# A change to a kernel

A Trainium2 kernel in raw Bass for eight cores. Each change is traced through the code before it is run; then its result is given, and at the end why.

## The inputs

From the reference program:

~~~python
kernel_name = 'mk_prb_d1_jaxref_1024_5dbbf7'
~~~

The reference program's inputs, by name, type and shape, before any split over the cores:

~~~text
L0_attn_x: float32 [32, 2048, 1024]
L0_attn_w_in: float32 [3072, 1024]
L0_attn_w_out: float32 [1024, 1024]
L0_ffn_weight_q: int8 [1024, 1024]
L0_ffn_weight_scale: float32 [1024]
L0_ffn_bias: float32 [1024]
~~~

## The kernel

This version passes the check below.

~~~python
import numpy as np
import ml_dtypes
import concourse.bass as bass
import concourse.mybir as mybir
from concourse.bass_utils import run_bass_kernel_spmd
from contextlib import ExitStack
F32 = mybir.dt.float32
BF16 = mybir.dt.bfloat16
I8 = mybir.dt.int8
U32 = mybir.dt.uint32
ALU = mybir.AluOpType
AF = mybir.ActivationFunctionType
AX = mybir.AxisListType.X
BF = ml_dtypes.bfloat16
H = 16
E = 1024
TOK = 512
NCORES = 8
SEQ = 2048
SLOPES = [2.0 ** (-(h + 1) * 8.0 / H) for h in range(H)]
MAGIC = 12582912.0
SCALE = 0.125
NE = 7
CENTER = 32.0
NPB = 5
PAIR2 = 3
NXR = 3
ENGS = ("sync", "tensor", "vector", "scalar", "gpsimd")
SEM_OF = {"tensor": "T", "vector": "V", "scalar": "S", "gpsimd": "G"}
TILES = [4, 0, 1, 2, 3]
STEPS = 5
SLOTS = 8
PER_BLOCK = STEPS * SLOTS
PLAN = [
    [("V", 0, 1), ("V", 0, 2), ("V", 0, 3), ("K", 2, 0), ("Q", 2, 0)],
    [("V", 1, 0), ("F", 0, 0), ("P", 0, 0), ("K", 3, 0), ("Q", 3, 0)],
    [("V", 1, 1), ("F", 0, 1), ("P", 0, 1), ("K", 4, 0), ("Q", 4, 0)],
    [("V", 1, 2), ("F", 1, 0), ("P", 1, 0), ("K", 5, 0), ("Q", 5, 0)],
    [("V", 1, 3), ("F", 1, 1), ("P", 1, 1), ("K", 6, 0), ("Q", 6, 0)],
    [("F", 2, 0), ("F", 2, 1), ("P", 2, 0), ("K", 7, 0), ("Q", 7, 0)],
    [("P", 2, 1), ("F", 3, 0), ("P", 3, 0), ("F", 3, 1), ("P", 3, 1)],
    [("K+", 0, 0), ("Q+", 0, 0), ("K+", 1, 0), ("Q+", 1, 0), ("V+", 0, 0)],
]
XN_LOAD = {(0, 0): 0, (1, 0): 1, (2, 0): 2, (3, 0): 3}
XN_STAT = {(1, 1): 0, (2, 1): 1, (3, 1): 2, (4, 1): 3}
XN_NORM = {(1, 2): 0, (2, 2): 1, (3, 2): 2, (4, 2): 3}
XN_AMAX = {(1, 4): 0, (2, 4): 1, (3, 4): 2, (4, 4): 3}
XN_TURN = {(6, 0): 0, (6, 1): 1, (6, 2): 2, (6, 3): 3}
XN_TURN_DMA = (5, 4)
XN_SCALES = (5, 0)
XR_LOAD_OWN = {(5, 0): 0, (7, 0): 1, (7, 3): 2}
XQ_MAKE_OWN = {(7, 1): 0}
XQ_TURN_OWN = {(7, 3): 0}
XR_LOAD = {(3, 0): 3}
XQ_MAKE = {(0, 2): 1, (1, 3): 2, (3, 2): 3}
XB_MAKE = {(0, 1): 0, (2, 3): 1, (4, 3): 2, (5, 2): 3}
XQ_TURN = {(0, 4): 1, (2, 3): 2, (4, 3): 3}
FROWS_AT = (2, 0)
LAST_SLOT = [("FO", 0, 0), ("FO", 0, 1), ("FO", 1, 0), ("FO", 1, 1), ("FO", 2, 0)]
END_PLAN = {(0, 0): ("F", 2, 1), (0, 2): ("F", 3, 0), (0, 3): ("F", 3, 1), (0, 4): ("P", 0, 0),
            (1, 0): ("P", 0, 1), (1, 1): ("P", 1, 0), (1, 2): ("P", 1, 1), (1, 3): ("P", 2, 0),
            (1, 4): ("P", 2, 1), (2, 0): ("P", 3, 0), (2, 1): ("P", 3, 1)}
LAST_LOAD = {(0, 1): 0, (0, 2): 1, (5, 0): 2, (6, 3): 3}
LAST_MAKE = {(4, 4): 0, (5, 3): 1, (6, 4): 2, (7, 2): 3}
LAST_TURN = {(5, 2): 0, (6, 3): 1, (7, 2): 2, (7, 4): 3}
LAST_BIAS = {(5, 2): 0, (6, 1): 1, (7, 1): 2}
END_BIAS = (0, 0)
FIRST_STAT = {(1, 0): 0, (1, 1): 1, (1, 2): 2, (1, 3): 3}
FIRST_AMAX = {(2, 0): 0, (2, 1): 1, (2, 2): 2, (2, 3): 3}
def _split3(x):
    out = []
    rest = np.asarray(x, np.float64)
    for _ in range(3):
        part = rest.astype(np.float32).astype(BF)
        out.append(part)
        rest = rest - part.astype(np.float64)
    return out
def _host_constants():
    c = {}
    c["ident"] = np.eye(128, dtype=BF)
    jj = np.arange(128)[None, :]
    pp = np.arange(128)[:, None]
    tri = np.zeros((128, 256), BF)
    tri[:, 0:128] = np.where(jj > pp, 0.0, 1.0).astype(BF)
    tri[:, 128:256] = np.where(jj < pp, 0.0, 1.0).astype(BF)
    c["tri"] = tri
    pos = np.arange(512, dtype=np.float64)
    er = np.zeros((2, NE, 2, PAIR2, 512), BF)
    for h in range(2 * PAIR2):
        s8 = 8.0 * SLOPES[h]
        keys = _split3(-s8 * (pos + CENTER + 256.0))
        for slot in range(2):
            sign = 1.0 if slot == 0 else -1.0
            off = _split3(np.full(512, sign * s8 * 256.0))
            rows = [np.full(512, s8).astype(BF)] + keys + off
            for r in range(NE):
                er[h % 2, r, slot, h // 2] = rows[r]
    c["erows"] = er.reshape(2, NE, 2 * PAIR2 * 512)
    kb = np.zeros((128, H - 2 * PAIR2, 8), np.float32)
    for h in range(2 * PAIR2, H):
        for chunk in range(8):
            kb[:, h - 2 * PAIR2, chunk] = SLOPES[h] * (256.0 - 128 * chunk - np.arange(128))
    c["kbias"] = kb.reshape(128, (H - 2 * PAIR2) * 8)
    one = np.ones(512, BF)
    q = pos.astype(np.float32).astype(BF)
    fr = np.zeros((3, NE, 2, 512), BF)
    for v, (qrow, sign) in enumerate([(np.zeros(512, BF), 1.0), (q, -1.0), (q, 1.0)]):
        rows = [qrow] + [one] * 3 + [(one * BF(sign)).astype(BF)] * 3
        for r in range(NE):
            fr[v, r, :] = rows[r][None, :]
    c["frows"] = fr.reshape(3, NE, 1024)
    return c
class Prog:
    def __init__(self, sem_names):
        self.ops = {e: [] for e in ENGS}
        self.cnt = {s: 0 for s in sem_names}
    def op(self, eng, fn, waits=(), inc=True):
        sem = SEM_OF[eng] if inc else None
        self.ops[eng].append((fn, list(waits), sem, 1))
        if sem is None:
            return None
        self.cnt[sem] += 1
        return (sem, self.cnt[sem])
    def dma(self, eng, dst, src, sem, waits=()):
        self.ops[eng].append((lambda e, d=dst, s=src: e.dma_start(out=d, in_=s), list(waits), sem, 16))
        self.cnt[sem] += 16
        return (sem, self.cnt[sem])
    def turn(self, dst, src, sem, waits=()):
        self.ops["sync"].append((lambda e, d=dst, s=src: e.dma_start_transpose(d, s), list(waits), sem, 16))
        self.cnt[sem] += 16
        return (sem, self.cnt[sem])
    def emit(self, block, sems):
        for eng_name in ENGS:
            ops_list = self.ops[eng_name]
            deco = {"sync": block.sync, "tensor": block.tensor, "vector": block.vector,
                    "scalar": block.scalar, "gpsimd": block.gpsimd}[eng_name]
            def body(eng, ops_list=ops_list):
                seen = {}
                for fn, waits, sem, amt in ops_list:
                    for (s, v) in waits:
                        if v > seen.get(s, 0):
                            eng.wait_ge(sems[s], v)
                            seen[s] = v
                    inst = fn(eng)
                    if sem is not None:
                        inst.then_inc(sems[sem], amt)
            deco(body)
def build_nc(n_seq=4, n_blk=4):
    nc = bass.Bass("TRN2", target_bir_lowering=False)
    NT = n_seq * n_blk
    def dram(name, shape, dt, kind="ExternalInput"):
        return nc.dram_tensor(name, shape, dt, kind=kind).ap()
    xh = dram("x", [NT * TOK, E], F32)
    outh = dram("out", [NT * TOK, E], F32, "ExternalOutput")
    w2h = dram("w2", [16, 128, 1024], F32)
    wvh = dram("wv", [2, 128, 4096], F32)
    wouth = dram("wout", [128, 8192], F32)
    wqh = dram("wq", [128, 8192], I8)
    wsbh = dram("wsb", [128, 1024], F32)
    biasbh = dram("biasb", [128, 1024], BF16)
    identh = dram("ident", [128, 128], BF16)
    trih = dram("tri", [128, 256], BF16)
    erowh = dram("erows", [2, NE, 2 * PAIR2 * 512], BF16)
    kbiash = dram("kbias", [128, (H - 2 * PAIR2) * 8], F32)
    frowh = dram("frows", [3, NE, 1024], BF16)
    w2bf = dram("w2bf", [16, 128, 1024], BF16, "Internal")
    with ExitStack() as ctx:
        def sb(name, shape, dt):
            return ctx.enter_context(nc.sbuf_tensor(name, shape, dt))
        wv_sb = sb("wv_sb", [128, 2 * 8 * 512], BF16)
        wout_sb = sb("wout_sb", [128, 8 * 1024], BF16)
        wq_sb = sb("wq_sb", [128, 8 * 1024], BF16)
        wqk = [sb(f"wqk{i}", [128, 1024], BF16) for i in range(4)]
        wsb_sb = sb("wsb_sb", [128, 1024], F32)
        biasb_sb = sb("biasb_sb", [128, 1024], BF16)
        ident_sb = sb("ident_sb", [128, 128], BF16)
        tri_sb = sb("tri_sb", [128, 256], BF16)
        xpre = [sb(f"xpre{i}", [128, 1024], F32) for i in range(2)]
        xn = [sb(f"xn{i}", [128, 1024], BF16) for i in range(4)]
        xres = [sb(f"xres{i}", [128, 1024], F32) for i in range(3)]
        xqt = sb("xqt", [128, 512], F32)
        xq = sb("xq", [128, 1024], BF16)
        xqfm = [sb(f"xqfm{i}", [128, 1024], BF16) for i in range(2)]
        xnfm = sb("xnfm", [128, 8 * 512], BF16)
        qa = sb("qa", [128, 4 * 512], BF16)
        qb = sb("qb", [128, 4 * 512], BF16)
        ka = sb("ka", [128, 2 * PAIR2 * 512], BF16)
        kb = sb("kb", [128, 2 * PAIR2 * 512], BF16)
        k2 = sb("k2", [128, 2 * (8 - PAIR2) * 512], BF16)
        q2 = sb("q2", [128, 2 * 512], BF16)
        kbias_sb = sb("kbias_sb", [128, (H - 2 * PAIR2) * 8], F32)
        vst = sb("vst", [128, 2 * 4 * 8 * 192], BF16)
        pbuf = [sb(f"p{i}", [128, 1024], BF16) for i in range(NPB)]
        ofm = [sb(f"ofm{i}", [128, 8 * 512], BF16) for i in range(2)]
        rbuf = sb("r", [128, 512], F32)
        ubuf = [sb(f"u{i}", [128, 512], F32) for i in range(4)]
        small = sb("small", [128, 122], F32)
        small_at = 0
        def cut(n, w):
            nonlocal small_at
            o = small_at
            small_at += n * w
            return [small[:, o + i * w:o + (i + 1) * w] for i in range(n)]
        stbn = cut(4, 12)
        mv = cut(4, 2)
        veps = cut(4, 1)
        negm = cut(3, 4)
        rstd = cut(3, 4)
        amx = cut(2, 4)
        xs = cut(3, 4)
        rxs = cut(1, 4)[0]
        alpha = cut(3, 4)
        mhalf = cut(1, 1)[0]
        def ps(name, cols):
            return ctx.enter_context(nc.psum_tensor(name, [128, cols], F32))
        sc = [ps(f"sc{i}", 1024) for i in range(2)]
        oa = ps("oa", 512)
        ob = ps("ob", 512)
        dn = [ps(f"dn{i}", 512) for i in range(2)]
        dma_sems = (["TN", "TQ0", "TQ1", "C", "CK", "CI", "CW", "CB", "XS2", "XS3", "WV0", "WV1", "WO", "WQ", "EA", "EB", "FA", "FB"]
                    + [f"W{i}" for i in range(4)] + [f"WG{i}" for i in range(4)] + [f"WS{i}" for i in range(4)]
                    + [f"XP{i}" for i in range(2)] + [f"XR{i}" for i in range(NXR)]
                    + [f"ST{i}" for i in range(8)])
        sem_names = ["T", "V", "S", "G"] + dma_sems
        sems = {s: ctx.enter_context(nc.semaphore(s)) for s in sem_names}
        P = Prog(sem_names)
        def kslot(h, slot, c0, w):
            t = ka if h % 2 == 0 else kb
            o = (slot * PAIR2 + h // 2) * 512 + c0
            return t[:, o:o + w]
        def k2slot(p, slot):
            o = (slot * (8 - PAIR2) + p - PAIR2) * 512
            return k2[:, o:o + 512]
        def q2tile(p):
            return q2[:, 512 * (p % 2):512 * (p % 2) + 512]
        def qtile(h, buf, c0, w):
            t = qa if h % 2 == 0 else qb
            return t[:, buf * 512 + c0:buf * 512 + c0 + w]
        def vlhs(h, slot, tc):
            o = ((slot * 4 + tc) * 8 + h // 2) * 192
            return vst[:, o:o + 128] if h % 2 == 0 else vst[:, o + 64:o + 192]
        def vdst(slot, tc, half):
            o = ((slot * 4 + tc) * 8 + half * 4) * 192
            v = vst[:, o:o + 768].rearrange("p (a c) -> p a c", a=4)
            first = v[:, :, 0:64]
            second = v[:, :, 128:192]
            return first, second
        def rows_of(t, tc):
            r = t * TOK + tc * 128
            return slice(r, r + 128)
        dn_free = [[], []]
        dn_next = 0
        sc_free = [[], []]
        o_free = []
        p_free = [[] for _ in range(NPB)]
        r_free = []
        u_free = [[] for _ in range(8)]
        wqk_free = [[] for _ in range(4)]
        wqk_ready = {}
        w2bf_done = {}
        k_done = {}
        q_done = {}
        v_done = {}
        k_seen = {}
        q_seen = {}
        v_seen = {}
        f_ready = {}
        ofm_done = {}
        ofm_free = [[], []]
        xnfm_ready = {}
        xnfm_free = []
        xpre_ready = {}
        xpre_free = [[], []]
        xn_ready = {}
        xn_free = [[] for _ in range(4)]
        xres_ready = {}
        xres_free = [[] for _ in range(NXR)]
        xb_ready = {}
        xq_ready = {}
        xq_free = []
        xqt_free = []
        xqfm_ready = {}
        xqfm_free = [[], []]
        stats = {}
        u_ready = {}
        sc_done = {}
        exp_done = {}
        mask_done = {}
        pv_plan = {}
        den_plan = {}
        norm_plan = {}
        after = []
        last_adds = []
        def xsrc(t, tc):
            return xpre[tc % 2] if t > 0 or tc < 2 else xres[tc - 2]
        ci_tok = P.dma("sync", ident_sb[:, :], identh, "CI")
        for tc in range(4):
            xpre_ready[(0, tc)] = P.dma("sync", xsrc(0, tc)[:, :], xh[rows_of(0, tc), :],
                                        f"XP{tc}" if tc < 2 else f"XS{tc}")
        z = []
        for t_, r0, r1 in [(ka, 64, 128), (kb, 0, 64)]:
            z.append(P.op("scalar", lambda e, a=t_, r0=r0, r1=r1: e.memzero(a[r0:r1, :])))
        for t_, r0, r1 in [(qa, 64, 128), (qb, 0, 64)]:
            z.append(P.op("scalar", lambda e, a=t_, r0=r0, r1=r1: e.memzero(a[r0:r1, :])))
        e_tok = [P.dma("sync", ka[64:64 + NE, :], erowh[0], "EA", waits=[z[0]]),
                 P.dma("sync", kb[0:NE, :], erowh[1], "EB", waits=[z[1]])]
        def load_frows(buf, variant, waits):
            a = P.dma("sync", qa[64:64 + NE, buf * 512:buf * 512 + 1024], frowh[variant], "FA", waits=waits)
            b = P.dma("sync", qb[0:NE, buf * 512:buf * 512 + 1024], frowh[variant], "FB")
            return [a, b]
        f_odd = load_frows(2, 2, [z[2], z[3]])
        f_even = load_frows(0, 0, f_odd)
        for buf in range(2):
            f_ready[buf] = f_even
            f_ready[2 + buf] = f_odd
        c_tok = P.dma("sync", tri_sb[:, :], trih, "C")
        kb_tok = P.dma("sync", kbias_sb[:, :], kbiash, "CK")
        late_c = {}
        def load_late_constants():
            late_c["wsb"] = P.dma("sync", wsb_sb[:, :], wsbh, "CW")
            late_c["biasb"] = P.dma("sync", biasb_sb[:, :], biasbh, "CB")
        QK = [(k, p) for p in range(8) for k in ("K", "Q")]
        def fc_of(seq):
            kind, p = QK[seq % 16]
            return 8 + p if kind == "K" else p
        def load_wqk(seq):
            if seq >= 16 * NT:
                return
            i = seq % 4
            if seq < 16:
                waits = wqk_free[i] + ([w2bf_done[seq - 4]] if seq >= 4 else [])
                wqk_ready[seq] = P.dma("gpsimd", wqk[i][:, :], w2h[fc_of(seq)], f"WG{i}", waits=waits)
                w2bf_done[seq] = P.dma("sync", w2bf[fc_of(seq)], wqk[i][:, :], f"WS{i}",
                                       waits=[wqk_ready[seq]])
            else:
                waits = list(wqk_free[i])
                if seq < 32:
                    waits += [w2bf_done[seq - 16], w2bf_done[12 + i]]
                wqk_ready[seq] = P.dma("sync", wqk[i][:, :], w2bf[fc_of(seq)], f"W{i}", waits=waits)
        g_half = P.op("gpsimd", lambda e: e.memset(mhalf[:, :], -0.5))
        for seq in range(4):
            i = seq
            wqk_ready[seq] = P.dma("gpsimd", wqk[i][:, :], w2h[fc_of(seq)], f"WG{i}")
        wv_tok = []
        ones_tok = []
        late_w = {}
        def load_wv0():
            wv_tok.append(P.dma("gpsimd", wv_sb[:, 0:4096], wvh[0], "WV0"))
        def set_ones():
            vones = vst[:, :].rearrange("p (a c) -> p a c", c=192)[:, :, 64:128]
            ones_tok.append(P.op("gpsimd", lambda e: e.memset(vones, 1.0)))
        def load_late_weights():
            wv_tok.append(P.dma("gpsimd", wv_sb[:, 4096:8192], wvh[1], "WV1"))
        def load_late_weights2():
            late_w["wq"] = P.dma("gpsimd", wq_sb[:, :], wqh, "WQ")
            late_w["wout"] = P.dma("gpsimd", wout_sb[:, :], wouth, "WO")
        for seq in range(4):
            w2bf_done[seq] = P.dma("sync", w2bf[fc_of(seq)], wqk[seq][:, :], f"WS{seq}",
                                   waits=[wqk_ready[seq]])
        def xn_load(t, tc):
            if (t, tc) not in xpre_ready:
                i = tc % 2
                xpre_ready[(t, tc)] = P.dma("sync", xpre[i][:, :], xh[rows_of(t, tc), :], f"XP{i}",
                                            waits=xpre_free[i])
        def xn_stat(t, tc):
            i, g = tc % 4, t % 3
            x = xsrc(t, tc)
            P.op("vector", lambda e: e.bn_stats(out=stbn[i][:, 0:6], in_=x[:, 0:512]),
                 waits=[xpre_ready[(t, tc)]], inc=False)
            v = P.op("vector", lambda e: e.bn_stats(out=stbn[i][:, 6:12], in_=x[:, 512:1024]))
            v = P.op("vector", lambda e: e.bn_aggr(out=mv[i][:, :], in_=stbn[i][:, :]), waits=[v])
            n = P.op("gpsimd", lambda e: e.tensor_scalar(
                out=negm[g][:, tc:tc + 1], in0=mv[i][:, 0:1], scalar1=-1.0, scalar2=0.0,
                op0=ALU.mult, op1=ALU.add), waits=[v])
            d = P.op("gpsimd", lambda e: e.tensor_scalar(
                out=x[:, :], in0=x[:, :], scalar1=negm[g][:, tc:tc + 1], scalar2=1.0,
                op0=ALU.add, op1=ALU.mult), waits=[n])
            stats[("d", t, tc)] = d
            ve = P.op("gpsimd", lambda e: e.tensor_scalar(
                out=veps[i][:, :], in0=mv[i][:, 1:2], scalar1=1e-5, scalar2=1.0,
                op0=ALU.add, op1=ALU.mult))
            stats[("rstd", t, tc)] = P.op("gpsimd", lambda e: e.tensor_tensor(
                out=rstd[g][:, tc:tc + 1], in0=veps[i][:, :], in1=mhalf[:, :], op=ALU.pow),
                waits=[ve, g_half])
        def xn_norm(t, tc):
            i, g = tc % 4, t % 3
            x = xsrc(t, tc)
            tok = P.op("gpsimd", lambda e: e.tensor_scalar(
                out=xn[tc][:, :], in0=x[:, :], scalar1=rstd[g][:, tc:tc + 1], scalar2=1.0,
                op0=ALU.mult, op1=ALU.mult),
                waits=[stats[("rstd", t, tc)], stats[("d", t, tc)]] + xn_free[tc])
            xn_ready[(t, tc)] = tok
        def xn_amax(t, tc):
            i, g = tc % 4, t % 3
            x = xsrc(t, tc)
            tok = P.op("vector", lambda e: e.tensor_reduce(
                out=amx[t % 2][:, tc:tc + 1], in_=x[:, :], axis=AX, op=ALU.max,
                apply_absolute_value=True), waits=[stats[("d", t, tc)]])
            if t == 0 and tc >= 2:
                xres_free[tc - 2][:] = [tok, xn_ready[(t, tc)]]
            else:
                xpre_free[tc % 2][:] = [tok, xn_ready[(t, tc)]]
            stats[("amx", t, tc)] = tok
        def xn_scales(t):
            g = t % 3
            v = P.op("vector", lambda e: e.tensor_tensor(
                out=rxs[:, :], in0=amx[t % 2][:, :], in1=rstd[g][:, :], op=ALU.mult),
                waits=[stats[("rstd", t, 3)], stats[("amx", t, 3)]])
            v = P.op("vector", lambda e: e.tensor_scalar(
                out=xs[g][:, :], in0=rxs[:, :], scalar1=1e-6, scalar2=1.0 / 127.0,
                op0=ALU.max, op1=ALU.mult), waits=[v])
            v = P.op("vector", lambda e: e.reciprocal(out=rxs[:, :], in_=xs[g][:, :]), waits=[v])
            v = P.op("vector", lambda e: e.tensor_tensor(
                out=alpha[g][:, :], in0=rxs[:, :], in1=rstd[g][:, :], op=ALU.mult), waits=[v])
            stats[("alpha", t)] = v
        def turn(src, ready):
            nonlocal dn_next
            b = dn_next % 2
            dn_next += 1
            bank = dn[b][:, :].bitcast(BF16)
            tok = None
            for ec in range(8):
                tok = P.op("tensor", lambda e, ec=ec: e.transpose(
                    bank[:, 128 * ec:128 * (ec + 1)], src[:, 128 * ec:128 * (ec + 1)], ident_sb[:, :]),
                    waits=(ready + [ci_tok] + dn_free[b]) if ec == 0 else (), inc=(ec == 7))
            return b, bank, tok
        def xn_turn_dma(t):
            for tc in range(4):
                dst = xnfm[:, :].rearrange("p (a b) -> p a b", b=512)[:, :, 128 * tc:128 * (tc + 1)]
                tok = P.turn(dst, xn[tc][:, :], "TN", [xn_ready[(t, tc)]] + xnfm_free)
            for tc in range(4):
                xn_free[tc] = [tok]
            xnfm_ready[t] = tok
        def xn_turn(t, tc):
            b, bank, tok = turn(xn[tc], [xn_ready[(t, tc)]])
            xn_free[tc] = [tok]
            def evac():
                dst = xnfm[:, :].rearrange("p (a b) -> p a b", b=512)[:, :, 128 * tc:128 * (tc + 1)]
                s = P.op("scalar", lambda e: e.copy(out=dst, in_=bank.rearrange("p (a b) -> p a b", a=8)),
                         waits=[tok] + xnfm_free)
                dn_free[b] = [s]
                xnfm_ready[t] = s
            after.append(evac)
        def xres_of(t, tc):
            if t == NT - 1 and tc < 2:
                return xpre[tc], xpre_free[tc], f"XP{tc}"
            i = (4 * t + (tc - 2 if t == NT - 1 else tc)) % NXR
            return xres[i], xres_free[i], f"XR{i}"
        def xr_load(t, tc):
            buf, free, sem = xres_of(t, tc)
            xres_ready[(t, tc)] = P.dma("sync", buf[:, :], xh[rows_of(t, tc), :], sem, waits=free)
        def xq_make(t, tc):
            buf, g = xres_of(t, tc)[0], t % 3
            for hf in range(2):
                cols = slice(512 * hf, 512 * hf + 512)
                a = P.op("gpsimd", lambda e, cols=cols: e.tensor_scalar(
                    out=xqt[:, :], in0=buf[:, cols], scalar1=negm[g][:, tc:tc + 1],
                    scalar2=alpha[g][:, tc:tc + 1], op0=ALU.add, op1=ALU.mult),
                    waits=[xres_ready[(t, tc)], stats[("alpha", t)]] + xqt_free)
                v = P.op("gpsimd", lambda e: e.tensor_scalar(
                    out=xqt[:, :], in0=xqt[:, :], scalar1=1.0, scalar2=MAGIC,
                    op0=ALU.mult, op1=ALU.add), waits=[a])
                v = P.op("gpsimd", lambda e, cols=cols: e.tensor_scalar(
                    out=xq[:, cols], in0=xqt[:, :], scalar1=1.0, scalar2=-MAGIC,
                    op0=ALU.mult, op1=ALU.add), waits=[v] + xq_free)
                xqt_free[:] = [v]
            xq_ready[(t, tc)] = v
            stats[("taken", t, tc)] = a
        def xq_bias(t, tc):
            buf = xres_of(t, tc)[0]
            for q in range(4):
                cols = slice(256 * q, 256 * q + 256)
                xb_ready[(t, tc)] = P.op("gpsimd", lambda e, cols=cols: e.tensor_tensor(
                    out=buf[:, cols], in0=buf[:, cols], in1=biasb_sb[:, cols], op=ALU.add),
                    waits=[late_c["biasb"], stats[("taken", t, tc)]])
        def xq_turn(t, tc):
            dst = xqfm[tc % 2][:, :].rearrange("p (a b) -> p a b", a=8)
            tok = P.turn(dst, xq[:, :], f"TQ{tc % 2}", [xq_ready[(t, tc)]] + xqfm_free[tc % 2])
            xq_free[:] = [tok]
            xqfm_ready[(t, tc)] = tok
        def group(n, lhs, rhs, waits):
            nonlocal dn_next
            b = dn_next % 2
            dn_next += 1
            tok = None
            for k in range(n):
                tok = P.op("tensor", lambda e, k=k: e.matmul(
                    out=dn[b][:, :], lhsT=lhs(k), rhs=rhs(k), start=(k == 0), stop=(k == n - 1)),
                    waits=(waits + dn_free[b]) if k == 0 else (), inc=(k == n - 1))
            return b, tok
        def group_kq(kind, t, p):
            seq = 16 * t + QK.index((kind, p))
            i = seq % 4
            b, tok = group(8, lambda k: wqk[i][:, 128 * k:128 * (k + 1)],
                           lambda k: xnfm[:, 512 * k:512 * (k + 1)],
                           [wqk_ready[seq], xnfm_ready[t]])
            wqk_free[i] = [tok]
            xnfm_free[:] = [tok]
            load_wqk(seq + 4)
            def evac():
                if p >= PAIR2:
                    if kind == "K":
                        dst, old = k2slot(p, t % 2), k_seen.get((t % 2, p), [])
                    else:
                        dst, old = q2tile(p), q_seen.get(("q2", p % 2), [])
                    v = P.op("vector", lambda e: e.tensor_copy(out=dst, in_=dn[b][:, :]), waits=[tok] + old)
                    dn_free[b] = [v]
                    (k_done if kind == "K" else q_done)[(t, p)] = [v]
                    return
                if kind == "K":
                    o = ((t % 2) * PAIR2 + p) * 512
                    da, db = ka[0:64, o:o + 512], kb[64:128, o:o + 512]
                    old = k_seen.get((t % 2, p), [])
                else:
                    buf = 2 * (t % 2) + p % 2
                    da, db = qa[0:64, buf * 512:buf * 512 + 512], qb[64:128, buf * 512:buf * 512 + 512]
                    old = q_seen.get(buf, [])
                s = P.op("scalar", lambda e: e.copy(out=da, in_=dn[b][0:64, :]), waits=[tok] + old)
                v = P.op("vector", lambda e: e.tensor_copy(out=db, in_=dn[b][64:128, :]), waits=[tok] + old)
                dn_free[b] = [s, v]
                (k_done if kind == "K" else q_done)[(t, p)] = [s, v]
            after.append(evac)
        def group_v(t, half, tc):
            b, tok = group(8, lambda k: xnfm[:, 512 * k + 128 * tc:512 * k + 128 * (tc + 1)],
                           lambda k: wv_sb[:, 4096 * half + 512 * k:4096 * half + 512 * (k + 1)],
                           [wv_tok[half], xnfm_ready[t]])
            xnfm_free[:] = [tok]
            def evac():
                first, second = vdst(t % 2, tc, half)
                src = dn[b][:, :].rearrange("p (a h d) -> p a h d", a=4, h=2)
                old = v_seen.get((t % 2, half), [])
                s = P.op("scalar", lambda e: e.copy(out=first, in_=src[:, :, 0, :]), waits=[tok] + old)
                s2 = P.op("scalar", lambda e: e.copy(out=second, in_=src[:, :, 1, :]))
                dn_free[b] = [s2]
                v_done[(t, half)] = s2
            after.append(evac)
        def u_of(t, tc, half):
            i = 2 * tc + half
            if t == NT - 1 and tc >= 2:
                return i, xn[i - 4][:, :].bitcast(F32)
            return i % 4, ubuf[i % 4][:, :]
        def group_f(t, tc, half):
            b, tok = group(8, lambda k: xqfm[tc % 2][:, 128 * k:128 * (k + 1)],
                           lambda k: wq_sb[:, 1024 * k + 512 * half:1024 * k + 512 * (half + 1)],
                           [xqfm_ready[(t, tc)], late_w["wq"]])
            xqfm_free[tc % 2] = [tok]
            ui, u = u_of(t, tc, half)
            g = t % 3
            cols = slice(512 * half, 512 * half + 512)
            def evac():
                v = P.op("vector", lambda e: e.scalar_tensor_tensor(
                    out=u[:, :], in0=dn[b][:, :], scalar=xs[g][:, tc:tc + 1],
                    in1=wsb_sb[:, cols], op0=ALU.mult, op1=ALU.mult),
                    waits=(xn_free[ui - 4] if ui >= 4 else []) + [tok, late_c["wsb"]] + u_free[ui])
                dn_free[b] = [v]
                u_ready[(t, tc, half)] = v
                if t == NT - 1:
                    last_adds.append((t, tc, half))
            after.append(evac)
        def add_rows(t, tc, half, ready):
            _, u = u_of(t, tc, half)
            buf, free, _ = xres_of(t, tc)
            for q in range(2):
                a = P.op("gpsimd", lambda e, q=q: e.tensor_tensor(
                    out=u[:, 256 * q:256 * q + 256], in0=u[:, 256 * q:256 * q + 256],
                    in1=buf[:, 512 * half + 256 * q:512 * half + 256 * q + 256], op=ALU.add),
                    waits=[ready, xb_ready[(t, tc)]])
            free[:] = [a]
            return a
        def group_p(t, tc, half):
            of = ofm[t % 2]
            b, tok = group(8, lambda k: of[:, 512 * k + 128 * tc:512 * k + 128 * (tc + 1)],
                           lambda k: wout_sb[:, 1024 * k + 512 * half:1024 * k + 512 * (half + 1)],
                           [ofm_done[(t, 7)], late_w["wout"]])
            ofm_free[t % 2] = [tok]
            ui, u = u_of(t, tc, half)
            cols = slice(512 * half, 512 * half + 512)
            def evac():
                v = P.op("vector", lambda e: e.tensor_tensor(
                    out=u[:, :], in0=dn[b][:, :], in1=u[:, :], op=ALU.add),
                    waits=[tok, u_ready[(t, tc, half)]])
                dn_free[b] = [v]
                a = v if t == NT - 1 else add_rows(t, tc, half, v)
                st = P.dma("sync", outh[rows_of(t, tc), 512 * half:512 * half + 512], u[:, :],
                           f"ST{ui}", waits=[a])
                u_free[ui] = [st]
            after.append(evac)
        def dense(t, item):
            kind, a, c = item
            if kind in ("K", "Q", "V"):
                if 0 <= t < NT:
                    group_v(t, a, c) if kind == "V" else group_kq(kind, t, a)
            elif kind in ("K+", "Q+", "V+"):
                if t + 1 < NT:
                    group_v(t + 1, a, c) if kind == "V+" else group_kq(kind[0], t + 1, a)
            elif kind == "FO":
                group_f(t, a, c)
            elif 1 <= t:
                group_f(t - 1, a, c) if kind == "F" else group_p(t - 1, a, c)
        def parts(t, j):
            first = t % n_blk == 0
            if j == 4:
                return [(4, 0, 512)]
            if j == 3:
                return [] if first else [(3, 0, 512)]
            cut = 128 * (j + 1)
            return ([] if first else [(j, 0, cut)]) + [(j + 5, cut, 512)]
        def key_of(t, c):
            return (t % 2, c - 4) if c >= 4 else ((t - 1) % 2, c)
        def scores(b, t, p, j):
            todo = parts(t, j)
            if not todo:
                return
            buf = 2 * (t % 2) + p % 2
            waits = (sc_free[b % 2] + k_done[(t, p)] + q_done[(t, p)] + f_ready[buf] + e_tok)
            tok = None
            for hp in range(2):
                h = 2 * p + hp
                for (c, c0, c1) in todo:
                    slot, tc = key_of(t, c)
                    last = hp == 1 and c == todo[-1][0]
                    tok = P.op("tensor", lambda e, h=h, slot=slot, tc=tc, c0=c0, c1=c1, hp=hp: e.matmul(
                        out=sc[b % 2][:, 512 * hp + c0:512 * hp + c1],
                        lhsT=kslot(h, slot, 128 * tc, 128), rhs=qtile(h, buf, c0, c1 - c0),
                        start=True, stop=True), waits=waits, inc=last)
                    waits = ()
            sc_done[b] = tok
            q_seen[buf] = [tok]
            for slot in range(2):
                k_seen[(slot, p)] = [tok]
        def scores2(b, t, p, j):
            todo = parts(t, j)
            if not todo:
                return
            waits = sc_free[b % 2] + k_done[(t, p)] + q_done[(t, p)]
            if t % n_blk:
                waits = waits + k_done[(t - 1, p)]
            tok = None
            for (c, c0, c1) in todo:
                slot, tc = key_of(t, c)
                for hp in range(2):
                    r = slice(64 * hp, 64 * hp + 64)
                    tok = P.op("tensor", lambda e, r=r, slot=slot, tc=tc, c0=c0, c1=c1, hp=hp: e.matmul(
                        out=sc[b % 2][:, 512 * hp + c0:512 * hp + c1],
                        lhsT=k2slot(p, slot)[r, 128 * tc:128 * tc + 128], rhs=q2tile(p)[r, c0:c1],
                        start=True, stop=True, tile_position=(64 * hp, 0)),
                        waits=waits, inc=(hp == 1 and c == todo[-1][0]))
                    waits = ()
            sc_done[b] = tok
            q_seen[("q2", p % 2)] = [tok]
            for slot in range(2):
                k_seen[(slot, p)] = [tok]
        def exps2(b, t, p, j):
            todo = parts(t, j)
            waits = [sc_done.get(b), kb_tok] + p_free[b % NPB]
            for (c, c0, c1) in todo:
                for hp in range(2):
                    o = (2 * (p - PAIR2) + hp) * 8 + c
                    tok = P.op("scalar", lambda e, c0=c0, c1=c1, hp=hp, o=o: e.activation(
                        out=pbuf[b % NPB][:, 512 * hp + c0:512 * hp + c1],
                        in_=sc[b % 2][:, 512 * hp + c0:512 * hp + c1], func=AF.Exp,
                        bias=kbias_sb[:, o:o + 1], scale=SCALE),
                        waits=waits, inc=(hp == 1 and c == todo[-1][0]))
                    waits = ()
            if todo:
                exp_done[b] = tok
                sc_free[b % 2] = [tok]
        def exps(b, t, j):
            todo = parts(t, j)
            if not todo:
                return
            c0 = todo[0][1]
            pt = pbuf[b % NPB][:, :].rearrange("p (h c) -> p h c", h=2)[:, :, c0:512]
            st = sc[b % 2][:, :].rearrange("p (h c) -> p h c", h=2)[:, :, c0:512]
            exp_done[b] = P.op("scalar", lambda e: e.activation(out=pt, in_=st, func=AF.Exp, scale=SCALE),
                               waits=[sc_done[b]] + p_free[b % NPB])
            sc_free[b % 2] = [exp_done[b]]
        def mask(b, t, j):
            todo = parts(t, j)
            if not todo:
                return
            first = t % n_blk == 0
            if j == 4:
                c0, m0, w = 0, 128, 128
            elif j == 3:
                c0, m0, w = 384, 0, 128
            elif first:
                c0, m0, w = 128 * (j + 1), 128, 128
            else:
                c0, m0, w = 128 * j, 0, 256
            pt = pbuf[b % NPB][:, :].rearrange("p (h c) -> p h c", h=2)[:, :, c0:c0 + w]
            m = tri_sb[:, m0:m0 + w].unsqueeze(1).to_broadcast([128, 2, w])
            mask_done[b] = P.op("vector", lambda e: e.tensor_tensor(out=pt, in0=pt, in1=m, op=ALU.mult),
                                waits=[exp_done[b], c_tok])
        def pv(bp, t, p, j, last):
            todo = parts(t, j)
            waits = [mask_done[bp], v_done[(t, p // 4)]] + ones_tok + (o_free if j == TILES[0] else [])
            if t % n_blk:
                waits.append(v_done[(t - 1, p // 4)])
            tok = None
            for hp in range(2):
                h = 2 * p + hp
                bank = oa if hp == 0 else ob
                for n, (c, c0, c1) in enumerate(todo):
                    slot, tc = key_of(t, c)
                    end = n == len(todo) - 1
                    tok = P.op("tensor", lambda e, h=h, slot=slot, tc=tc, c0=c0, c1=c1, hp=hp, bank=bank,
                               end=end: e.matmul(
                        out=bank[:, c0:c1], lhsT=vlhs(h, slot, tc),
                        rhs=pbuf[bp % NPB][:, 512 * hp + c0:512 * hp + c1],
                        start=(j == TILES[0]), stop=(last and end)),
                        waits=waits, inc=(hp == 1 and end))
                    waits = ()
            p_free[bp % NPB] = [tok]
            for slot in range(2):
                v_seen[(slot, p // 4)] = [tok]
            return tok
        def den(t, p, tok):
            r = rbuf
            P.op("scalar", lambda e: e.activation(out=r[0:64, :], in_=oa[64:128, :], func=AF.Ln),
                 waits=[tok] + r_free, inc=False)
            s = P.op("scalar", lambda e: e.activation(out=r[64:128, :], in_=ob[0:64, :], func=AF.Ln))
            return P.op("scalar", lambda e: e.activation(out=r[:, :], in_=r[:, :], func=AF.Exp, scale=-1.0),
                        waits=[s])
        def norm(t, p, tok):
            r = rbuf
            dst = ofm[t % 2]
            old = ofm_free[t % 2] if p == 0 else []
            P.op("vector", lambda e: e.tensor_tensor(
                out=dst[0:64, 512 * p:512 * (p + 1)], in0=oa[0:64, :], in1=r[0:64, :], op=ALU.mult),
                waits=[tok] + old, inc=False)
            v = P.op("vector", lambda e: e.tensor_tensor(
                out=dst[64:128, 512 * p:512 * (p + 1)], in0=ob[64:128, :], in1=r[64:128, :], op=ALU.mult))
            o_free[:] = [v]
            r_free[:] = [v]
            ofm_done[(t, p)] = v
        last_mask = None
        for t in range(-1, NT + 1):
            for slot in range(SLOTS):
                for i in range(STEPS):
                    b = PER_BLOCK * (t + 1) + STEPS * slot + i
                    at = (slot, i)
                    own = 0 <= t < NT
                    j = TILES[i]
                    halves = own and slot >= PAIR2
                    if own and not halves:
                        scores(b, t, slot, j)
                    first2 = slot == PAIR2 and i == 0
                    if halves and (b % 2 == 0 or first2):
                        for n in range(b, b + 2 - b % 2):
                            scores2(n, t, (n % PER_BLOCK) // STEPS, TILES[n % STEPS])
                    if halves and b % 2 == 1:
                        exps2(b, t, slot, j)
                    todo, after[:] = list(after), []
                    for f in todo:
                        f()
                    if b in norm_plan:
                        norm(*norm_plan.pop(b))
                    if last_mask is not None:
                        mask(*last_mask)
                        last_mask = None
                    if b in den_plan:
                        tp, pp, tok = den_plan.pop(b)
                        norm_plan[b + 1] = (tp, pp, den(tp, pp, tok))
                    if own:
                        if not halves:
                            exps(b, t, j)
                        elif b % 2 == 0:
                            exps2(b, t, slot, j)
                        last_mask = (b, t, j)
                        n_tiles = [k for k in TILES if parts(t, k)]
                        if j in n_tiles:
                            beat = b - i + {0: 4, 1: 4, 2: 5, 3: 5, 4: 6}[i]
                            pv_plan.setdefault(beat, []).append((b, t, slot, j, j == n_tiles[-1]))
                    if t == NT:
                        if at in END_PLAN:
                            dense(t, END_PLAN[at])
                    else:
                        dense(t, LAST_SLOT[i] if t == NT - 1 and slot == 7 else PLAN[slot][i])
                    if 0 < t + 1 < NT and at == XN_TURN_DMA:
                        xn_turn_dma(t + 1)
                    if t + 1 == 0 and at in XN_TURN:
                        xn_turn(t + 1, XN_TURN[at])
                    load_at, make_at, turn_at = (
                        (LAST_LOAD, LAST_MAKE, LAST_TURN) if t == NT - 1
                        else (XR_LOAD_OWN, XQ_MAKE_OWN, XQ_TURN_OWN))
                    if own and at in turn_at:
                        xq_turn(t, turn_at[at])
                    if 0 <= t - 1 < NT - 1 and at in XQ_TURN:
                        xq_turn(t - 1, XQ_TURN[at])
                    for (bp, tp, pp, jp, lastp) in pv_plan.pop(b, []):
                        tok = pv(bp, tp, pp, jp, lastp)
                        if lastp:
                            base = bp - TILES.index(jp)
                            den_plan[base + 7] = (tp, pp, tok)
                    if t + 1 < NT:
                        if at in XN_LOAD:
                            xn_load(t + 1, XN_LOAD[at])
                        stat_at, norm_at, amax_at = (
                            (XN_STAT, XN_NORM, XN_AMAX) if t >= 0 else (FIRST_STAT, FIRST_STAT, FIRST_AMAX))
                        if at in stat_at:
                            xn_stat(t + 1, stat_at[at])
                        if at in norm_at:
                            xn_norm(t + 1, norm_at[at])
                        if at in amax_at:
                            xn_amax(t + 1, amax_at[at])
                        if at == XN_SCALES:
                            xn_scales(t + 1)
                    if own and at in load_at:
                        xr_load(t, load_at[at])
                    if own and at in make_at:
                        xq_make(t, make_at[at])
                    if 0 <= t - 1 < NT - 1:
                        if at in XR_LOAD:
                            xr_load(t - 1, XR_LOAD[at])
                        if at in XQ_MAKE:
                            xq_make(t - 1, XQ_MAKE[at])
                        if at in XB_MAKE:
                            xq_bias(t - 1, XB_MAKE[at])
                    for item in [k for k in last_adds if (k[0], k[1]) in xb_ready]:
                        last_adds.remove(item)
                        u_ready[item] = add_rows(*item, u_ready[item])
                    if t == NT - 1 and at in LAST_BIAS:
                        xq_bias(t, LAST_BIAS[at])
                    if t == NT and at == END_BIAS:
                        xq_bias(t - 1, 3)
                    if t == -1 and at == (1, 1):
                        load_wv0()
                    if t == -1 and at == (3, 0):
                        set_ones()
                    if t == 0 and at == (2, 0):
                        load_late_constants()
                    if t == -1 and at == (7, 0):
                        load_late_weights()
                    if t == 0 and at == (4, 0):
                        load_late_weights2()
                    if own and at == FROWS_AT and t % 2 == 1 and t + 1 < NT:
                        fr = load_frows(0, 0 if (t + 1) % n_blk == 0 else 1, q_seen[0] + q_seen[1])
                        f_ready[0] = f_ready[1] = fr
        for f in after:
            f()
        P.ops["sync"].append((lambda e: e.nop(), [(s, P.cnt[s]) for s in dma_sems if P.cnt[s]], None, 1))
        block = ctx.enter_context(nc.Block())
        P.emit(block, sems)
    return nc
def _shard_inputs(L0_attn_x, L0_attn_w_in, L0_attn_w_out, L0_ffn_weight_q,
                  L0_ffn_weight_scale, L0_ffn_bias, n_seq=4, n_cores=NCORES):
    x = np.ascontiguousarray(np.asarray(L0_attn_x, np.float32))
    w_in = np.asarray(L0_attn_w_in, np.float32)
    w_out = np.asarray(L0_attn_w_out, np.float32)
    wq = np.asarray(L0_ffn_weight_q, np.int8)
    ws = np.asarray(L0_ffn_weight_scale, np.float32)
    bi = np.asarray(L0_ffn_bias, np.float32)
    w_inT = np.ascontiguousarray(w_in.T)
    w2 = np.ascontiguousarray(
        w_inT.reshape(8, 128, 24, 128).transpose(2, 1, 0, 3)[0:16].reshape(16, 128, 1024))
    wv = np.ascontiguousarray(
        w_inT[:, 2048:3072].reshape(8, 128, 2, 512).transpose(2, 1, 0, 3).reshape(2, 128, 4096))
    wout = np.ascontiguousarray(w_out.T.reshape(8, 128, 1024).transpose(1, 0, 2).reshape(128, 8192))
    wqT = np.ascontiguousarray(wq.T.reshape(8, 128, 1024).transpose(1, 0, 2).reshape(128, 8192))
    wsb = np.ascontiguousarray(np.broadcast_to(ws[None, :], (128, 1024)))
    biasb = np.ascontiguousarray(np.broadcast_to(bi[None, :], (128, 1024)).astype(BF))
    consts = _host_constants()
    shared = dict(w2=w2, wv=wv, wout=wout, wq=wqT, wsb=wsb, biasb=biasb, **consts)
    in_maps = []
    for c in range(n_cores):
        m = dict(shared)
        m["x"] = np.ascontiguousarray(x[c * n_seq:(c + 1) * n_seq].reshape(n_seq * SEQ, E))
        in_maps.append(m)
    return in_maps
def kernel(L0_attn_x, L0_attn_w_in, L0_attn_w_out, L0_ffn_weight_q,
           L0_ffn_weight_scale, L0_ffn_bias):
    in_maps = _shard_inputs(L0_attn_x, L0_attn_w_in, L0_attn_w_out,
                            L0_ffn_weight_q, L0_ffn_weight_scale, L0_ffn_bias)
    nc = build_nc(n_seq=4, n_blk=4)
    res = run_bass_kernel_spmd(nc, in_maps, core_ids=list(range(NCORES)))
    out = np.concatenate([r["out"].reshape(4, SEQ, E) for r in res.results], axis=0)
    return np.ascontiguousarray(out.astype(np.float32))
~~~

## The check

Each version is built for the chip and then run in the instruction-level simulator with its race detector on. The run must end, and the outputs must be finite and agree with the reference within bounds. A version can fail by a data race, a semaphore race, a deadlock, NaN or inf, wrong values, a read of memory that it has not written, or a refusal by the build. The simulator fills memory that was never written with NaN and refuses most reads of bytes that still belong to an earlier tile. The race detector takes semaphore waits and drains, with what follows from them, as order. Queue order serves between TensorE's matmuls and transposes, except in the row-tile case below; on another engine it does not order a compute instruction's write after an earlier compute instruction's read, whatever the distance. It also counts as data races, when nothing orders them, two engines on one PSUM bank and 32-partition quadrant, reads included; two matmuls from different row tiles of one tiling mode into one bank and quadrant; and two Pool instructions in which different Q7 cores both read or both write the same 16 partitions, the cores being counted from each operand's start partition. A wait on an engine's compute instruction covers its earlier compute instructions. Most reads of SBUF or PSUM bytes last written under another tensor's name are refused, padding included.

## Change 1, to the kernel above

~~~diff
--- before.py
+++ after.py
@@ -30,13 +30,15 @@
 TILES = [4, 0, 1, 2, 3]
 STEPS = 5
 SLOTS = 8
+PV_BEAT = {0: 4, 1: 4, 2: 5, 3: 5, 4: 6}
+PV_BEAT_ODD = {0: 4, 1: 4, 2: 5, 3: 5, 4: 5}
 PER_BLOCK = STEPS * SLOTS
 PLAN = [
     [("V", 0, 1), ("V", 0, 2), ("V", 0, 3), ("K", 2, 0), ("Q", 2, 0)],
-    [("V", 1, 0), ("F", 0, 0), ("P", 0, 0), ("K", 3, 0), ("Q", 3, 0)],
-    [("V", 1, 1), ("F", 0, 1), ("P", 0, 1), ("K", 4, 0), ("Q", 4, 0)],
-    [("V", 1, 2), ("F", 1, 0), ("P", 1, 0), ("K", 5, 0), ("Q", 5, 0)],
-    [("V", 1, 3), ("F", 1, 1), ("P", 1, 1), ("K", 6, 0), ("Q", 6, 0)],
+    [("V", 1, 0), ("F", 0, 0), ("V", 1, 1), ("K", 3, 0), ("Q", 3, 0)],
+    [("V", 1, 2), ("P", 0, 0), ("V", 1, 3), ("K", 4, 0), ("Q", 4, 0)],
+    [("F", 0, 1), ("P", 0, 1), ("F", 1, 0), ("K", 5, 0), ("Q", 5, 0)],
+    [("P", 1, 0), ("F", 1, 1), ("P", 1, 1), ("K", 6, 0), ("Q", 6, 0)],
     [("F", 2, 0), ("F", 2, 1), ("P", 2, 0), ("K", 7, 0), ("Q", 7, 0)],
     [("P", 2, 1), ("F", 3, 0), ("P", 3, 0), ("F", 3, 1), ("P", 3, 1)],
     [("K+", 0, 0), ("Q+", 0, 0), ("K+", 1, 0), ("Q+", 1, 0), ("V+", 0, 0)],
@@ -51,10 +53,10 @@
 XR_LOAD_OWN = {(5, 0): 0, (7, 0): 1, (7, 3): 2}
 XQ_MAKE_OWN = {(7, 1): 0}
 XQ_TURN_OWN = {(7, 3): 0}
-XR_LOAD = {(3, 0): 3}
-XQ_MAKE = {(0, 2): 1, (1, 3): 2, (3, 2): 3}
+XR_LOAD = {(3, 3): 3}
+XQ_MAKE = {(0, 2): 1, (1, 3): 2, (4, 2): 3}
 XB_MAKE = {(0, 1): 0, (2, 3): 1, (4, 3): 2, (5, 2): 3}
-XQ_TURN = {(0, 4): 1, (2, 3): 2, (4, 3): 3}
+XQ_TURN = {(0, 4): 1, (3, 2): 2, (5, 0): 3}
 FROWS_AT = (2, 0)
 LAST_SLOT = [("FO", 0, 0), ("FO", 0, 1), ("FO", 1, 0), ("FO", 1, 1), ("FO", 2, 0)]
 END_PLAN = {(0, 0): ("F", 2, 1), (0, 2): ("F", 3, 0), (0, 3): ("F", 3, 1), (0, 4): ("P", 0, 0),
@@ -241,10 +243,8 @@
             return vst[:, o:o + 128] if h % 2 == 0 else vst[:, o + 64:o + 192]
         def vdst(slot, tc, half):
             o = ((slot * 4 + tc) * 8 + half * 4) * 192
-            v = vst[:, o:o + 768].rearrange("p (a c) -> p a c", a=4)
-            first = v[:, :, 0:64]
-            second = v[:, :, 128:192]
-            return first, second
+            v = vst[:, o:o + 768].rearrange("p (a h d) -> p a h d", a=4, h=3)
+            return v[:, :, 0:3:2, :]
         def rows_of(t, tc):
             r = t * TOK + tc * 128
             return slice(r, r + 128)
@@ -526,11 +526,10 @@
                            [wv_tok[half], xnfm_ready[t]])
             xnfm_free[:] = [tok]
             def evac():
-                first, second = vdst(t % 2, tc, half)
-                src = dn[b][:, :].rearrange("p (a h d) -> p a h d", a=4, h=2)
                 old = v_seen.get((t % 2, half), [])
-                s = P.op("scalar", lambda e: e.copy(out=first, in_=src[:, :, 0, :]), waits=[tok] + old)
-                s2 = P.op("scalar", lambda e: e.copy(out=second, in_=src[:, :, 1, :]))
+                s2 = P.op("scalar", lambda e: e.copy(
+                    out=vdst(t % 2, tc, half), in_=dn[b][:, :].rearrange("p (a h d) -> p a h d", a=4, h=2)),
+                    waits=[tok] + old)
                 dn_free[b] = [s2]
                 v_done[(t, half)] = s2
             after.append(evac)
@@ -770,7 +769,7 @@
                         last_mask = (b, t, j)
                         n_tiles = [k for k in TILES if parts(t, k)]
                         if j in n_tiles:
-                            beat = b - i + {0: 4, 1: 4, 2: 5, 3: 5, 4: 6}[i]
+                            beat = b - i + (PV_BEAT_ODD if halves and slot % 2 else PV_BEAT)[i]
                             pv_plan.setdefault(beat, []).append((b, t, slot, j, j == n_tiles[-1]))
                     if t == NT:
                         if at in END_PLAN:
@@ -792,7 +791,7 @@
                         tok = pv(bp, tp, pp, jp, lastp)
                         if lastp:
                             base = bp - TILES.index(jp)
-                            den_plan[base + 7] = (tp, pp, tok)
+                            den_plan[base + (6 if pp >= PAIR2 and pp % 2 else 7)] = (tp, pp, tok)
                     if t + 1 < NT:
                         if at in XN_LOAD:
                             xn_load(t + 1, XN_LOAD[at])
~~~

### Trace

1. Hunks in order.
 - `PV_BEAT`, `PV_BEAT_ODD` are new tables; the odd one puts the fifth PV tile at beat 5 instead of 6.
 - `PLAN` rows 1-4 move V half 1 to (1,0),(1,2),(2,0),(2,2), and F/P for tc 0 and 1 later. These touch dn banks, vst, `xqfm`, `ubuf`, `ofm`.
 - `XR_LOAD` tc 3 moves (3,0)→(3,3); `XQ_MAKE` tc 3 moves (3,2)→(4,2); `XQ_TURN` tc 2 moves (2,3)→(3,2) and tc 3 moves (4,3)→(5,0). These touch `xres`, `xqt`, `xq`, `xqfm`, XR*, TQ*.
 - `vdst` returns one 4-D view; `group_v` evacuates with one ScalarE copy.
 - The PV beat choice and `den_plan[base + 6]` apply to pairs 3, 5, 7: `pbuf`, oa, ob, rbuf.

2. PV beat. For slot 3, base is odd. The tile i=4 is exponentiated at base+4 by `exps2` and masked at base+5 through `last_mask`, in a part of the step ahead of the `pv_plan.pop(b, [])` loop. So `mask_done[bp]` exists when pv at base+5 reads it. In a first block `j == 3` has no parts and the last tile is i=3, also beat 5. The tiles append in order i=2, 3, 4, so `start` and `stop` still fall on the first and last. Nothing is missing here.

3. Does den come too early? pv last is at base+5; den at base+6 waits that token; norm is at base+7. The next pair's first pv is at base+9 and takes `o_free` from that norm. The previous even pair's norm is at base-5+8 = base+3, before pv at base+4. rbuf: den at base+6 waits `r_free` from base+3. Pair 7's den lands at (0,1) of the next block and norm at (0,2), before the earliest P group, including END_PLAN's P at (0,4). Plan keys: even dens fall at base+2 relative to an odd base, so no key collides. Every wait names a token emitted earlier, so emission order is itself a valid schedule and no cycle arises.

4. V half 1. The evacs run at (1,1),(1,3),(2,1),(2,3). They overwrite vst slot t%2, pairs 4-7, last read by block t-1's pair 7, whose last pv is at beat base+5 = (0,0) of block t. `v_seen[(slot, 1)]` is set there, before (1,1). The first reader is pair 4 in slot 4, and it waits `v_done[(t,1)]`, the last evac. `wv_tok[1]` is made at t=-1, (7,0). `XN_TURN_DMA` at (5,4) comes after the Q7 group of that step, so `xnfm_free` covers all V groups.

5. The V view. 768 columns split as 4×3×64; `0:3:2` picks h=0 and h=2, which are columns 0-63 and 128-191 of each 192, the former `first` and `second`. The source is [128,4,2,64] of one fp32 PSUM bank, the same shape. ScalarE may read PSUM and write bf16 SBUF. The ones at 64:128 stay untouched. Waiting for `s2` now covers the whole copy. Legal and equivalent.

6. F and P order. F00 (1,1), F01 (3,0), F10 (3,2), F11 (4,1), F20 (5,0), F21 (5,1), F30 (6,1), F31 (6,3). P00 (2,1), P01 (3,1), P10 (4,0), P11 (4,2), P20 (5,2), P21 (6,0), P30 (6,2), P31 (6,4). Each P's evac follows its F's evac; the closest is F31's evac at (6,4) against P31's at (7,0). u0: P00's store is emitted at (2,2), before F20's evac at (5,1). u2: P10's at (4,1), before F30's at (6,2).

7. `xqfm` reuse. Turn 2 at (3,2) writes `xqfm[0]` after F01 (3,0). Turn 3 at (5,0) writes `xqfm[1]` after F11 (4,1). F20 at (5,0) finds turn 2 made at (3,2). Own turn 0 at (7,3) follows F21. In the last block `LAST_TURN` (5,2) follows F21 at (5,1), and (6,3) comes after that step's F31. All are covered by `xqfm_free`.

8. `xres` ring. Load 3 at (3,3) shares a slot with tc 0, whose add_rows for P01 is emitted at (3,2). Load 0 at (5,0) needs P11's evac at (4,3). Bias 3 at (5,2) follows make 3 at (4,2). Closed.

9. `xq` is a single buffer, so make and turn must alternate. In an ordinary block: make1 (0,2), turn1 (0,4), make2 (1,3), turn2 (3,2), make3 (4,2), turn3 (5,0), own make0 (7,1), own turn0 (7,3). That alternates. Does the last block, t = NT-1 = 15, alternate too? There both the t-1 tables and the LAST tables run. `XQ_MAKE` gives make(14,3) at (4,2); `LAST_MAKE = {(4, 4): 0, ...}` gives make(15,0) at (4,4); `XQ_TURN` gives turn(14,3) only at (5,0); `LAST_TURN` gives turn(15,0) at (5,2). With the old (4,3) the turn came ahead of (4,4); now it comes after.

10. Following it. make(15,0) writes `xq[:, cols]` on GpSimd with `waits=[v] + xq_free`. `xq_free` is set only in `xq_turn`, so at (4,4) it holds the token of turn(14,2) from (3,2). Nothing makes it wait for turn(14,3). turn(14,3) is a sync DMA reading `xq[:, :]`, waiting `xq_ready[(14,3)]`, the G value from (4,2), plus `xqfm_free[1]`, the F11 token.

11. Could another wait order them? Sync waits between (4,4) and (5,0): the store of P11 at (4,3) waits add_rows' G token, older than the make; weight loads wait on PE tokens. The xr_load at (5,0) is emitted after the turn. So sync reaches the turn with no wait covering make(15,0)'s writes. On the other side, GpSimd's make waits on `xres_ready[(15,0)]` (XP0, loaded at (0,1)), alpha, `xqt_free` and turn(14,2). No path leads from turn(14,3) to it. The DMA read of `xq` and the GpSimd writes are unordered both ways: a data race on every schedule. If the write wins, rows 384-511 of block 14 quantize from block 15's rows, so values would be wrong as well.

12. Weighing. The PV, den, V view, `xqfm`, `xres` and u changes all close. The remaining fault is `xq` in block 15, certain in the dependency graph, and the detector should report it before any output comparison. Wrong values rank second. The forecast is a data race on `xq` between the sync transpose of (14,3) and GpSimd's xq_make(15,0).

Verdict before the run: it fails with a data race (chance of passing: 3 in 100).

### Result

The version failed with a data race.

~~~text
RaceCondition: Single-core race (core 0)
WRITE(xq) without proper synchronization with prior op READ(xq) that updates TQ1 to 480, but this WRITE only waited on TQ1 >= 464. The prior op is SDMA packets on HWDGE queue of SP (qSPDynamicHW) engines 0,1,2,3,4,5,6,7,8,9,10,11,12,13,14,15 (#642 on engine 0).
Prior Instruction I-1216 :  SP DmaTransposeAnt out=[dt.bfloat16@xqfm1_set:[[1024, 128], [128, 8], [1, 128]]] in=[dt.bfloat16@xq_set:[[1024, 128], [1, 1024]]] tile_src_rows=16 tile_src_cols=128  update:S[TQ1]+=16
Current Instruction I-20637 :  PL TensorScalarPtr out=[dt.bfloat16@xq_set:[[1024, 128], [1, 512]]] in=[dt.float32@xqt_set:[[512, 128], [1, 512]], 1, -12582912] op0=AluOpType.mult reverse0=False op1=AluOpType.add reverse1=False apply_transpose=False is_tensor_scalar_addr=False is_scalar_tensor_tensor=False is_tensor_tensor_scan=False negate_second_output=False  update:S[G]++1
~~~

## Trying a fix

Steps 9 to 11 found it: `TQ1` 480 is turn(14,3), the prior read of `xq`; `464`, turn(14,1), is all that make(15,0), the current write, waited for. `LAST_MAKE` must place make 0 after that turn; this leaves the moved tables alone.

~~~diff
--- before.py
+++ after.py
@@ -64,5 +64,5 @@
             (1, 4): ("P", 2, 1), (2, 0): ("P", 3, 0), (2, 1): ("P", 3, 1)}
 LAST_LOAD = {(0, 1): 0, (0, 2): 1, (5, 0): 2, (6, 3): 3}
-LAST_MAKE = {(4, 4): 0, (5, 3): 1, (6, 4): 2, (7, 2): 3}
+LAST_MAKE = {(5, 0): 0, (5, 3): 1, (6, 4): 2, (7, 2): 3}
 LAST_TURN = {(5, 2): 0, (6, 3): 1, (7, 2): 2, (7, 4): 3}
 LAST_BIAS = {(5, 2): 0, (6, 1): 1, (7, 1): 2}
~~~

At (5,0) the `XQ_TURN` branch precedes the make branch, so make(15,0) takes turn(14,3)'s token from `xq_free`. Its own turn at (5,2) and bias at (5,2) still follow it, and makes and turns alternate through block 15. No buffer or semaphore is added, and every wait names an earlier token, so a deadlock is unlikely. The remaining risk is a fault elsewhere in change 1 that this late race hid. Chance of passing: 93 in 100.

The patched version passed the check.

The run confirms that the race is gone and that it hid no other fault; the patched version was not run on a chip. The patch cures the fault, giving up one step of lead for make(15,0). Two wordings are false: `464` "is all that make(15,0)" waited for, since it also waits for turn(14,2) on TQ0; and "must", since `XQ_TURN`'s tc 3 at (4,3) would also put the turn first.

## Why change 1 failed

The deciding rule is in the code: waits are captured at emission, so a make is held only by the turn that last set `xq_free`. The count on TQ1 came from make(14,2), earlier in GpSimd's stream; make(15,0) itself took turn(14,2)'s TQ0 value. Before the change, turn(14,3) at (4,3) was emitted one step ahead of make(15,0) at (4,4). A chip is exposed too, since the Trainium skill ("DMA: Bandwidth & Descriptors") gives completion semaphores as the author's ordering and no path joins the two. Wrong rows of block 14 would be the damage (not run).

The trace in hindsight. The forecast was right. Step 9 decided it by interleaving both tables in block 15; steps 10 and 11 showed that neither side waits for the other. Step 1 is loose where it says that F/P for tc 0 and 1 move later, since F(0,0), F(1,1) and P(1,1) keep their steps, as the list in step 6 shows. Step 6 calls F31 and P31 the closest pair, but F01, F11 and F30 also precede their P by one step. Step 11 names sync waits between (4,4) and (5,0), but in block 15 none is emitted there before the turn: P11's store is at (4,3), and no weight load is left by then. Its conclusion stands. The wrong values that steps 11 and 12 rank second come from this same race and were not run; in the patched version the outputs agree with the reference. That version keeps the PV, V and F/P moves and the three changed `XQ` and `XR` tables, so the run bears out the closures in steps 2 to 8 together, none of them alone.

To carry over. When a schedule table moves a write or a release of a single buffer whose waits are captured at emission, interleave it with every other table active in the same block, the last block's special tables included, and check that each reader is emitted before the next writer.
